# A change to a kernel

A Trainium2 kernel in raw Bass. Each change is traced through the code before it is run; then its result is given, and at the end why.

## The inputs

The reference program's inputs, by name, type and shape:

~~~text
L0_attn_x: float32 [4, 512, 128]
L0_attn_w_qkv: float32 [128, 384]
L0_attn_w_proj: float32 [128, 128]
L0_ffn_Wg: float32 [8, 128, 128]
L0_ffn_Wu: float32 [8, 128, 128]
L0_ffn_Wd: float32 [8, 128, 128]
L0_ffn_Wr: float32 [128, 8]
L0_ffn_temperature: float32 [1]
L1_attn_Wq: float32 [128, 128]
L1_attn_bq: float32 [128]
L1_attn_Wk: float32 [128, 128]
L1_attn_bk: float32 [128]
L1_attn_Wv: float32 [128, 128]
L1_attn_bv: float32 [128]
L1_attn_Wo: float32 [128, 128]
L1_attn_bo: float32 [128]
L1_ffn_router_w: float32 [32, 128]
L1_ffn_router_bias: float32 [32]
L1_ffn_gate_w: float32 [32, 128, 128]
L1_ffn_up_w: float32 [32, 128, 128]
L1_ffn_down_w: float32 [32, 128, 128]
L1_ffn_sgate_w: float32 [512, 128]
L1_ffn_sup_w: float32 [512, 128]
L1_ffn_sdown_w: float32 [128, 512]
~~~

## The kernel

This version passes the check below. Parts that the changes do not touch are left out, as marked.

~~~python
import math
from contextlib import ExitStack
import numpy as np
import concourse.bass as bass
from concourse import mybir
F32 = mybir.dt.float32
F32R = mybir.dt.float32r
U32 = mybir.dt.uint32
I32 = mybir.dt.int32
ALU = mybir.AluOpType
ACT = mybir.ActivationFunctionType
AX = mybir.AxisListType.X
P = 128
class Signal:
    def __init__(self, sem, step=1):
        self.sem, self.step, self.base = sem, step, 0
        self.inc = sem, step
    def __call__(self, n):
        return self.sem, self.base + n * self.step
    def ends(self, n):
        self.base += n * self.step
def build(nc, a, out):
    B, S, D = a["x"].shape
    T = B * S
    NT = T // P
    TB = S // P
    GW = 4 * P
    NG = T // GW
    PE, DVE, SCL, POOL, SP = nc.tensor, nc.vector, nc.scalar, nc.gpsimd, nc.sync
    with ExitStack() as ctx:
        def sb(name, shape, dt=F32, scope=ctx):
            return scope.enter_context(nc.sbuf_tensor(name, shape, dt))
        def signal(name, step=1):
            return Signal(ctx.enter_context(nc.semaphore(name)), step)
        banks = ctx.enter_context(nc.psum_tensor("banks", [P, 8, 512], F32))
        bank = [banks[:, n, :] for n in range(8)]
# ... lines 37 to 39 left out
        xn = rows_x[:, :, 0:D]
        xnT = sb("xnT", [P, T])
        ident = sb("ident", [P, P])
        ident2 = sb("ident2", [P, 64])
        headmask = sb("headmask", [P, 16])
# ... lines 45 to 47 left out
        ones, before = sb("ones", [P, P]), sb("before", [P, P])
# ... lines 49 to 75 left out
        wproj = load_small("wproj", [D, D], a["wproj"])
# ... lines 77 to 82 left out
        def constants():
# ... lines 84 to 114 left out
            for n in range(2):
                POOL.affine_select(out=upto[:, 32 * n:32 * n + 32], in_=ones[0:32, 0:32], compare_op=ALU.is_ge, fill=0.0,
                                   base=-n, pattern=[[1, 32]], channel_multiplier=-1).then_inc(*pool_const.inc)
# ... lines 118 to 132 left out
        def DV(instruction):
            instruction.then_inc(*dve_chain.inc)
            links["dve"] += 1
            DVE.wait_ge(*dve_chain(links["dve"]))
        def PO(instruction):
            instruction.then_inc(*pool_chain.inc)
            links["pool"] += 1
            POOL.wait_ge(*pool_chain(links["pool"]))
# ... lines 141 to 148 left out
        class Norm:
# ... lines 150 to 179 left out
            def copy(self, g):
                SCL.wait_ge(*self.transposed(g))
                SCL.copy(xnT[:, g * GW:(g + 1) * GW], bank[6][:, :]).then_inc(*xT_ready.inc)
# ... lines 183 to 187 left out
        x_high, x_low = sb("x_high", [P, T], F32R), sb("x_low", [P, T], F32R)
# ... lines 189 to 191 left out
                self.high, self.low = (sb(f"w_{n}{name}", [P, 2, P], F32R, scope) for n in ("high", "low"))
        kept = [Expert(f"{n}") for n in range(4)]
# ... lines 194 to 204 left out
        r_home = sb("r_home", [P, 4, NT, 32])
# ... lines 206 to 210 left out
        class FFN0:
            E = 8
# ... lines 213 to 278 left out
        NE, TOPK, SHARED = 32, 4, 4
        ROWS = P // 2
        PAIRS_OF_TILES = (T * TOPK // ROWS + NE) // 2
        QUADS = PAIRS_OF_TILES // 4
        SLOT, GOAL_WEIGHT, WEIGHT = slice(D, D + TOPK), slice(D + TOPK, ROW), slice(D + 2 * TOPK, ROW)
# ... lines 284 to 291 stand in the diff
            loaded = signal("routed_loaded", 16)
            w, scratch = sb("routed_w", [P, NE, 3 * P]), sb("routed_scratch", [P, 64 * P])
        routed = Routed()
        def parts_of(flat):
            taken = [0]
            def part(*shape):
                start = taken[0]
                taken[0] += math.prod(shape)
                piece = flat[:, start:taken[0]]
                return piece if len(shape) == 1 else piece.rearrange("p (a b) -> p a b", b=shape[1])
            return part
# ... lines 303 to 321 left out
        class Sorted:
# ... lines 323 to 344 left out
            def scalar_split(self, g):
                cols = slice(g * GW, (g + 1) * GW)
# ... lines 347 to 411 left out
            def vector_low(self, g):
                cols = slice(g * GW, (g + 1) * GW)
                DVE.wait_ge(*x_high_ready(self.splits + g + 1))
                DVE.tensor_tensor(x_low[:, cols], xnT[:, cols], x_high[:, cols], ALU.subtract).then_inc(*sorted_low_ready.inc)
            def tensor_logits(self, g):
# ... lines 417 to 421 left out
                for t in range(4):
                    cols = slice((4 * g + t) * P, (4 * g + t + 1) * P)
# ... lines 424 to 563 left out
                def sync_engine():
                    def load_rows(q):
                        for h in range(2):
                            SP.load(sp_register[8 * h:8 * h + 8], table[0:1, 1, h, 4 * q:4 * q + 8])
                    SP.wait_ge(*table_ready(1))
                    load_rows(0)
                    SP.wait_ge(*down_done(self.steps))
                    SP.wait_ge(*dispatched(4 * TOPK * NG))
                    for q in range(QUADS):
                        if q > 2:
                            SP.wait_ge(*quad(tT_mm, q - 3))
                            SP.wait_ge(*goal_ready(q - 2))
                        if q > 0 and q % 2 == 0:
                            load_rows(q)
                        for i in range(4):
                            for h in range(2):
                                row = SP.snap(sp_register[8 * h + 4 * (q % 2) + i], min_val=0, max_val=NE * T - ROWS)
                                SP.dma_start(tile[q % 3][ROWS * h:ROWS * h + ROWS, i, :], sorted_rows[bass.ds(row, ROWS), :]).then_inc(
                                    *(head_loaded if q == 0 and i > 1 else tile_loaded[q % 3]).inc)
                        if q == 3 and self.another:
                            load_experts(kept, a["ffn1_w"][0:4, :, :, :], 0)
                    for p in range(6):
                        SP.wait_ge(*returned[p](4 * len(range(p, QUADS, 6))))
                    for g in range(NG):
                        SP.dma_start(back[g].rearrange("p t n d -> p t (n d)"),
                                     expert_rows[g * TOPK * GW:(g + 1) * TOPK * GW, :].rearrange("(t p n) d -> p t (n d)", p=P, n=TOPK)
                                     ).then_inc(*back_loaded[g].inc)
# ... lines 591 to 884 left out
        def ffn0(updated, outer, norm, srt=None, following=None):
# ... lines 886 to 919 left out
            def sync_engine():
                if not first:
                    SP.wait_ge(*updated[-1])
                load_experts(fresh[0:4], a["ffn0_w"][known:known + 4, :, :, :], 0)
                if first:
                    load_x(2)
                    load_x(3)
                load_experts(fresh[4:8], a["ffn0_w"][4:8, :, :, :] if first else a["ffn1_w"][0:4, :, :, :], 1)
                if srt:
                    for c in range(8):
                        SP.dma_start(routed.w[:, 4 * c:4 * c + 4, :], a["ffn1_w"][4 + 4 * c:8 + 4 * c, :, :, :]
                                     .rearrange("e k c n -> k e (c n)")).then_inc(*routed.loaded.inc)
# ... lines 932 to 1015 left out
            def vector_engine():
                def split(g):
                    cols = slice(g * GW, (g + 1) * GW)
# ... lines 1019 to 1085 left out
            def tensor_engine():
                def gate_up(s):
# ... lines 1088 to 1090 left out
                    q, cols = s % 2, slice(g * GW, (g + 1) * GW)
# ... lines 1092 to 1157 left out
        H, HD, M = 16, 8, 64
        NK = H // 2
        R = S // M
        HALF = [slice(0, 64), slice(64, P)]
        res_done = signal("res_done")
        q_mm, k_mm, v_mm = signal("q_mm"), signal("k_mm"), signal("v_mm")
        q_ready, k_ready, v_ready = signal("q_ready"), signal("k_ready"), signal("v_ready")
        def attn0(updated, scope, norm):
            def own(name, shape):
# ... lines 1167 to 1180 stand in the diff
            K = [in_low(NK, M) for b in range(B)]
            KT = in_low(NK, M)
            E1 = [in_down(H * M) for p in range(2)]
            E1T = [own(f"E1T_{p}", [P, NK, P]) for p in range(2)]
# ... lines 1185 to 1221 stand in the diff
            bankY = bank[7], bank[6], bank[4], bank[5]
            bankW = bank[3], bank[5], bank[6], bank[7]
            def product(b):
                return banks[:, 2 * b:2 * b + 2, :].rearrange("p g (k c) -> p (g k) c", c=P)
# ... lines 1226 to 1232 left out
            def slot(i):
                return bank[4 + (i + i // 4) % 2]
            def slot_free(i):
                return yT_ready(i // 4) if i % 4 == 1 else e3t_ready(i - 2 + (i % 4 == 0))
# ... lines 1237 to 1253 stand in the diff
                    if b == 2:
                        norm.copy(NG - 1)
                    cols = slice(b * S, (b + 1) * S)
                    SCL.wait_ge(*q_mm(b + 1))
                    SCL.mul(qT[:, cols], bank[3 * (b % 2)][:, :], HD ** -0.5).then_inc(*q_ready.inc)
                    SCL.wait_ge(*v_mm(b + 1))
                    SCL.copy(v_sb[:, b * TB:(b + 1) * TB, :], bank[3 * (b % 2) + 2][:, :].rearrange("p (j d) -> p j d", d=D)).then_inc(*v_ready.inc)
# ... lines 1261 to 1267 left out
                def kernel2(n):
                    b, step = divmod(n, 4)
                    if step == 0 and b < B:
                        SCL.wait_ge(*k2_sub(b + 1))
                        SCL.activation(K[b][:, :, :], K[b][:, :, :], ACT.Exp).then_inc(*k2_exp.inc)
                    elif step == 2 and b < B:
# ... lines 1274 to 1276 left out
                        SCL.copy(KT[:, :, :], pv(bank[6])).then_inc(*KT_ready.inc)
                def evict3(i):
                    if not by_dve(i):
# ... lines 1280 to 1282 left out
                        SCL.copy(E3T[i % 8], slot(i)[:, :]).then_inc(*t3_act.inc)
                def evict_yT(q):
                    SCL.wait_ge(*yT_mm(q + 1))
                    SCL.copy(yT[:, q, :], bank[4 + q % 2][:, 0:P]).then_inc(*yT_ready.inc)
                for n in range(NI // 2 + 3):
# ... lines 1288 to 1293 left out
                    if 0 < n <= NI // 2:
                        evict3(2 * n - 2)
                        evict3(2 * n - 1)
                SCL.wait_ge(*y_ready(B))
# ... lines 1298 to 1332 stand in the diff
                def evict_k(b):
                    DVE.wait_ge(*k_mm(b + 1))
                    DVE.tensor_copy(kT[:, b * S:(b + 1) * S], bank[3 * (b % 2) + 1][:, :]).then_inc(*k_ready.inc)
                def sums(b, src, lm, ready):
                    DVE.wait_ge(*ready(b + 1))
                    return DVE.tensor_reduce(out=lm[:, b, :], in_=src[:, b * S:(b + 1) * S].rearrange("p (m r) -> p m r", r=R),
                                             axis=AX, op=ALU.add)
                def q_landmarks(b):
                    sums(b, qT, qlm, q_ready)
                def k_landmarks(b):
                    sums(b, kT, klm, k_ready).then_inc(*lm_sum.inc)
                    DVE.wait_ge(*lm_sum(b + 1))
                    for lm in (qlm, klm):
                        last = DVE.tensor_scalar(lm[:, b, :], lm[:, b, :], 1.0 / R, None, ALU.mult)
                    last.then_inc(*lm_ready.inc)
                def by_heads(b, half):
                    DVE.wait_ge(*lm_ready(b + 1))
# ... lines 1350 to 1352 left out
                    if half:
                        last.then_inc(*QB_ready.inc)
# ... lines 1355 to 1368 left out
                DVE.wait_ge(*attn0_const(1))
# ... lines 1370 to 1373 left out
                def kernel2(n):
# ... lines 1375 to 1386 left out
                    elif step == 1:
# ... lines 1388 to 1390 left out
                        DVE.tensor_tensor(kc[:, :, :], kc[:, :, :], m8(s2[:, :]), ALU.mult).then_inc(*k2_ready.inc)
                    elif step == 2:
                        DVE.wait_ge(*ksum_mm(b + 1))
                        DV(DVE.tensor_reduce(out=rden[:, b, :], in_=pv(bank2), axis=AX, op=ALU.max))
                        DVE.reciprocal(rden[:, b, :], rden[:, b, :]).then_inc(*rden_ready.inc)
                def evict3(i):
                    if by_dve(i):
# ... lines 1398 to 1400 left out
                        DVE.tensor_copy(E3T[i % 8], slot(i)[:, :]).then_inc(*t3_dve.inc)
# ... lines 1402 to 1417 left out
                DVE.wait_ge(*e3_ready(NI))
                DV(DVE.reciprocal(s3[:, :, :], s3[:, :, :]))
                for b in range(B):
                    DVE.wait_ge(*y_mm(b + 1))
                    for j in range(2):
                        yj = bankY[b][:, j * P:(j + 1) * P].rearrange("p (g j h d) -> p g j h d", j=2, h=2, d=HD)
                        for h, r in enumerate(HALF):
                            last = DVE.tensor_tensor(A[b][r, j:NK:2, M:TC], yj[r, :, j, h, :],
                                                     s3[r, b, j:NK:2].unsqueeze(2).broadcast_to([64, 4, HD]), ALU.mult)
                    last.then_inc(*y_ready.inc)
# ... lines 1428 to 1491 stand in the diff
                    cols = slice(b * S, (b + 1) * S)
                    bq, bk, bv = (bank[3 * (b % 2) + n] for n in range(3))
                    PE.wait_ge(*norm.ready(b))
                    if b == 1:
# ... lines 1496 to 1499 left out
                    if b > 1:
                        PE.wait_ge(*q_ready(b - 1))
                        PE.wait_ge(*k_ready(b - 1))
                        PE.wait_ge(*v_ready(b - 1))
                    PE.matmul(bq[:, :], wqkv[:, 0:D], xnT[:, cols], start=True, stop=True).then_inc(*q_mm.inc)
                    PE.matmul(bk[:, :], wqkv[:, D:2 * D], xnT[:, cols], start=True, stop=True).then_inc(*k_mm.inc)
# ... lines 1506 to 1510 left out
                PE.wait_ge(*q_ready(B))
                PE.wait_ge(*k_ready(B))
                PE.wait_ge(*v_ready(B))
                def scores3(i):
                    b, k, rows = item(i)
                    if i % NK == 0:
                        PE.wait_ge(*QB_ready(b + 1))
                    if i > 3:
                        PE.wait_ge(*e3_ready(i - 3))
                    PE.matmul(bank[i % 4][:, :], Qp(b, k)[rows], kT[rows, b * S:(b + 1) * S], start=True, stop=True).then_inc(*s3_mm.inc)
# ... lines 1521 to 1554 left out
                def values3(q):
                    PE.wait_ge(*e3t_ready(4 * q + 2))
                    PE.wait_ge(*e3t_ready(4 * q + 3))
                    for j in range(TB):
                        for i in range(4 * q, 4 * q + 4):
                            b, k, rows = item(i)
# ... lines 1561 to 1582 left out
                def times(b, X, cols, done):
                    for k in range(NK):
                        for r in HALF:
                            c = k % 4 * P
# ... lines 1587 to 1680 stand in the diff
            def own(name, shape):
                return sb(name, shape, F32, inner)
            NW = 2 * S // P - 1
            HALVES = [range(0, NW, 2), range(1, NW, 2)]
# ... lines 1685 to 1691 left out
            qT, kT = ([own(f"{n}{p}", [P, S]) for p in range(2)] for n in ("qT1", "kT1"))
# ... lines 1693 to 1695 left out
            done = [res_done(b + 1) for b in range(B)]
# ... lines 1697 to 1784 left out
            def vector_engine():
# ... lines 1786 to 1788 left out
                def maximum(b, h):
                    k = len(HALVES[h])
                    DVE.wait_ge(*sc_mm(2 * b + h + 1))
                    DVE.tensor_reduce(out=mw[:, b, WA * h:WA * h + k], in_=bank[h][:, 0:k * P].rearrange("p (w c) -> p w c", c=P),
                                      axis=AX, op=ALU.max, negate=True).then_inc(*mw_ready.inc)
# ... lines 1794 to 1799 left out
                def residual(b):
                    xs = x[:, b * TB:(b + 1) * TB, :]
                    DVE.wait_ge(*po_mm(b + 1))
                    DVE.tensor_tensor(xs, bank[6][:, :].rearrange("p (j d) -> p j d", d=D), xs, ALU.add).then_inc(*res_done.inc)
# ... lines 1804 to 1854 left out
            def tensor_engine():
# ... lines 1856 to 1897 left out
                def output(b):
                    PE.wait_ge(*(norm.ready(b + 1) if b + 1 < B else srt.norm.ready(b - 1)))
                    PE.matmul(bank[6][:, :], ones[:, :], bo_row[:, :].unsqueeze(1).broadcast_to([P, TB, D]), start=True, stop=False,
                              skip_group_check=True)
                    PE.wait_ge(*oT_ready(b + 1))
                    for j in range(TB):
                        last = PE.matmul(bank[6][:, j * P:(j + 1) * P], oT[b % 2][:, j * P:(j + 1) * P], wo1[:, :], start=False,
                                         stop=j == TB - 1, skip_group_check=True)
                    last.then_inc(*po_mm.inc)
# ... lines 1907 to 1961 left out
            for signal_of_b in (q_mm, k_mm, q_ready, k_ready, res_done):
                signal_of_b.ends(B)
            for signal_of_half in (v_mm, v_ready):
                signal_of_half.ends(2 * B)
# ... lines 1966 to 1972 stand in the diff
            one = Sorted("0", scope, norms[3], NG, 32, 3, 9, True)
            ffn0(updated, scope, norms[2], srt=one)
        with ExitStack() as scope:
            two = Sorted("1", scope, norms[5], 0, 0, 0, 0, False)
            attn1(one, scope, norms[4], two)
        stored = signal("stored", 16)
        o = out.rearrange("b (t p) d -> p (b t) d", p=P)
        for g in range(NG):
            two.vector_sum(g)
            SP.wait_ge(*two.combined[g])
            SP.dma_start(o[:, 4 * g:4 * g + 4, :], x[:, 4 * g:4 * g + 4, :]).then_inc(*stored.inc)
        SP.wait_ge(*stored(NG))
_X = "x wqkv wproj Wr temp WrT rbias Wq Wk Wv Wo bq bk bv bo ffn0_w ffn1_w".split()
def kernel(**inputs):
# ... lines 1987 to 1992 left out
    rows = lambda w: w.reshape(4, P, w.shape[1])
# ... lines 1994 to 2015 left out
~~~

## The check

Each version is built for the chip and then run in the instruction-level simulator with its race detector on. The run must end, and the outputs must be finite and agree with the reference within bounds. A version can fail by a data race, a semaphore race, a deadlock, NaN or inf, wrong values, a read of memory that it has not written, or a refusal by the build. The simulator fills memory that was never written with NaN and refuses most reads of bytes that still belong to an earlier tile.

## Change 1, to the kernel above

~~~diff
--- before.py
+++ after.py
@@ -284,8 +284,8 @@
         sorted_rows = nc.dram_tensor("sorted_rows", (NE * T, ROW), F32, kind="Internal").ap()
         expert_rows = nc.dram_tensor("expert_rows", (TOPK * T + 4 * QUADS * P, D), F32, kind="Internal").ap()
         zeroed = signal("zeroed", 16)
-        def clear_sorted_rows():
-            for c in range(NE * T // (16 * P)):
+        def clear_sorted_rows(chunks):
+            for c in chunks:
                 SP.dma_start(sorted_rows[c * 16 * P:(c + 1) * 16 * P, :].rearrange("(p r) w -> p r w", r=16),
                              zeros[:, :].unsqueeze(1).broadcast_to([P, 16, ROW])).then_inc(*zeroed.inc)
         class Routed:
@@ -1167,14 +1167,21 @@
                 return sb(name, shape, F32, scope)
             in_high, in_low, in_down = (parts_of(flat) for flat in (
                 routed.scratch[:, :], routed.w[:, 0:20, :].rearrange("p e c -> p (e c)"), routed.w[:, 20:NE, :].rearrange("p e c -> p (e c)")))
-            qT, kT = own("qT", [P, T]), in_high(T)
+            qT, kT = r_home[:, :, :, :].rearrange("p a t e -> p (a t e)"), in_high(T)
             v_sb = in_high(NT, D)
             klm, qlm = in_low(B, M), in_low(B, M)
-            QB, KB = in_high(B, H * M), own("KB", [P, B, H * M])
-            m1 = [own(f"m1_{p}", [P, NK]) for p in range(2)]
-            r1 = own("r1", [P, NK, 2])
+            QB = in_high(B, H * M)
+            GH, STACK = 32, 96
+            NG4, MAXROWS = P // GH, slice(STACK, STACK + H)
+            qS = sb("qS", [STACK + H, NG4, T], F32R, scope)
+            KS = [home[0:STACK + H, n * H * M:(n + 1) * H * M] for home in (x_high, x_low) for n in range(2)]
+            KL = [kept[b].w[0:STACK, 0:2, :].rearrange("p c n -> p (c n)") for b in range(B)]
+            k_high, k_low = xn[:, 0:2, :], xn[:, 2:4, :]
+            hm4 = own("hm4", [STACK, 4])
+            mrow = own("mrow", [P, 4, P])
             E3 = sg + hT
-            yT = own("yT", [P, 2 * B, P])
+            yT = xnT[:, 0:2 * B * P].rearrange("p (n c) -> p n c", c=P)
+            svT = [xnT[:, (2 + p) * GW:(3 + p) * GW] for p in range(2)]
             PAIRS = (0, 2, 4, 6, 1, 3, 5, 7)
             m3, s3 = own("m3", [P, B, NK]), own("s3", [P, B, NK])
             m2, s2, rden = own("m2", [P, NK]), own("s2", [P, NK]), own("rden", [P, B, NK])
@@ -1185,37 +1192,59 @@
             TC = M + HD
             A, Q = ([in_low(NK, TC) for b in range(B)] for n in ("A", "Q"))
             y = [A[b][:, :, M:TC] for b in range(B)]
-            A_part = [in_down(NK, M) for b in range(B)]
+            staged = [in_down(GW) for n in range(4)]
+            A_part = [t.rearrange("p (k m) -> p k m", m=M) for t in staged]
+            staged = [t.bitcast(F32R) for t in staged]
             y_part = [own(f"y_part{b}", [P, NK, HD]) for b in range(B)]
             E3T = [half for e in [t[:, :, :].rearrange("p k c -> p (k c)") for t in E1T] + [t[:, :] for t in E1]
                    for half in (e[:, 0:GW], e[:, GW:2 * GW])]
             scaled = E1T + [e[:, :].rearrange("p (k c) -> p k c", c=P) for e in E1]
-            WC = 2 * HD + 2
-            WB = own("WB", [P, B, NK, WC])
-            sv = [own(f"sv{p}", [P, D]) for p in range(2)]
-            svT = [own(f"svT{p}", [P, D]) for p in range(2)]
+            E1T2 = [E3T, [flat[:, n * GW:(n + 1) * GW] for flat in (kT, v_sb[:, :, :].rearrange("p t d -> p (t d)")) for n in range(4)]]
+            late = parts_of(QB[:, :, :].rearrange("p b c -> p (b c)"))
+            WV, OS, REP, R1 = (late(n) for n in (B * NK * GH, NK * GH, 4 * P, P))
+            WV = WV.rearrange("p (b k c) -> p b k c", b=B, c=GH)
+            OS, REP = OS.rearrange("p (k c) -> p k c", c=GH), REP.rearrange("p (s f) -> p s f", f=P)
             def m8(ap2):
                 return ap2.unsqueeze(2).broadcast_to([P, NK, M])
             def pv(b):
                 return b[:, :].rearrange("p (k m) -> p k m", m=M)
             attn0_const = signal("attn0_const")
             def attn0_constants():
-                PO(POOL.memset(WB[:, :, :, :], 0.0))
-                PO(POOL.memset(WB[0:64, :, :, 2 * HD:2 * HD + 1], 1.0))
-                POOL.memset(WB[64:P, :, :, 2 * HD + 1:WC], 1.0).then_inc(*attn0_const.inc)
-                POOL.wait_ge(*attn0_const(1))
-            lm_sum, lm_ready, QB_ready, KB_ready = (signal(n) for n in ("lm_sum", "lm_ready", "QB_ready", "KB_ready"))
+                for n in range(3):
+                    PO(POOL.tensor_copy(hm4[GH * n:GH * n + GH, :], headmask[GH * n:GH * n + GH, 4 * n:4 * n + 4]))
+                POOL.memset(mrow[:, :, :], 0.0).then_inc(*attn0_const.inc)
+            def late_constants():
+                POOL.wait_ge(*k2_mm(B))
+                POOL.wait_ge(*s3_mm(NI))
+                PO(POOL.memset(WV[:, :, :, :], 0.0))
+                PO(POOL.memset(OS[:, :, :], 0.0))
+                PO(POOL.memset(REP[:, :, :], 1.0))
+                for k in range(NK):
+                    for h, r in enumerate(HALF):
+                        for c in (2 * k + h, 2 * k + h + H):
+                            last = POOL.memset(OS[r, k, c:c + 1], 1.0)
+                PO(last)
+                PO(POOL.affine_select(out=REP[:, :, :], in_=REP[:, :, :], compare_op=ALU.is_ge, fill=0.0,
+                                      base=0, pattern=[[8 * GH, 4], [1, P]], channel_multiplier=-8))
+                POOL.affine_select(out=REP[:, :, :], in_=REP[:, :, :], compare_op=ALU.is_ge, fill=0.0,
+                                   base=7, pattern=[[-8 * GH, 4], [-1, P]], channel_multiplier=8).then_inc(*late_const.inc)
+            lm_sum, lm_ready, QB_ready, late_const = (signal(n) for n in ("lm_sum", "lm_ready", "QB_ready", "late_const"))
+            q_split, k_split, KS_ready = signal("q_split"), signal("k_split"), signal("KS_ready")
+            q_stacked, k_stacked = [signal(f"q_stacked{b}", 16) for b in range(B)], signal("k_stacked", 16)
             s3_mm, m3_ready, e3_ready, t3_mm = signal("s3_mm"), signal("m3_ready"), signal("e3_ready"), signal("t3_mm")
             t3_act, t3_dve, yT_mm, yT_ready, y_mm = (signal(n) for n in ("t3_act", "t3_dve", "yT_mm", "yT_ready", "y_mm"))
             k2_mm, k2_sub, k2_exp, k2_ready = signal("k2_mm"), signal("k2_sub"), signal("k2_exp"), signal("k2_ready")
             ksum_mm, kt_mm, rden_ready, KT_ready = signal("ksum_mm"), signal("kt_mm"), signal("rden_ready"), signal("KT_ready")
             kk_mm, A_ready, y_ready = signal("kk_mm"), signal("A_ready"), signal("y_ready")
-            AA_mm, QQ_mm = ([signal(f"{n}{b}") for b in range(B)] for n in ("AA_mm", "QQ_mm"))
-            Q_ready, next_ready = ([signal(f"{n}{b}") for b in range(B)] for n in ("Q_ready", "next_ready"))
-            scaled_ready, part_ready = ([signal(f"{n}{b}") for b in range(B)] for n in ("scaled_ready", "part_ready"))
+            AA_mm, QQ_mm, Q_ready, next_ready, scaled_ready, part_ready = (
+                signal(n) for n in ("AA_mm", "QQ_mm", "Q_ready", "next_ready", "scaled_ready", "part_ready"))
+            def turn(signal_of_turn, n, b):
+                return signal_of_turn(B * (n - 1) + b + 1)
             W_mm, W_ready = signal("W_mm"), signal("W_ready")
-            s1_mm, e1_in, e1_ready, t1_mm, t1_ready = (signal(n) for n in ("s1_mm", "e1_in", "e1_ready", "t1_mm", "t1_ready"))
-            sv_mm, sv_ready, svT_mm, svT_ready, pr_mm = (signal(n) for n in ("sv_mm", "sv_ready", "svT_mm", "svT_ready", "pr_mm"))
+            s1_mm, m1_ready, mT_mm, mT_ready = (signal(n) for n in ("s1_mm", "m1_ready", "mT_mm", "mT_ready"))
+            sT_mm, e1_ready, sv_mm, total_ready = (signal(n) for n in ("sT_mm", "e1_ready", "sv_mm", "total_ready"))
+            rep_mm, svT_ready, pr_mm = (signal(n) for n in ("rep_mm", "svT_ready", "pr_mm"))
+            values_out = signal("values_out")
             NI = B * NK
             Qp = lambda b, k: QB[:, b, k * 2 * M:(k + 1) * 2 * M]
             bank2 = bank[7]
@@ -1237,17 +1266,46 @@
             def pool_engine():
                 norm.power(NG - 1)
                 attn0_constants()
-                hm = headmask[:, :].unsqueeze(2).broadcast_to([P, H, M])
                 for b in range(B):
-                    POOL.wait_ge(*lm_ready(b + 1))
-                    POOL.tensor_tensor(KB[:, b, :].rearrange("p (h m) -> p h m", m=M),
-                                       klm[:, b, :].unsqueeze(1).broadcast_to([P, H, M]), hm, ALU.mult).then_inc(*KB_ready.inc)
-                    POOL.wait_ge(*KB_ready(b + 1))
+                    high, low = staged[2 * (b % 2):2 * (b % 2) + 2]
+                    POOL.wait_ge(*q_ready(b + 1))
+                    if b > 1:
+                        POOL.wait_ge(*q_stacked[b - 2](12))
+                    PO(POOL.tensor_copy(high, qT[:, b * S:(b + 1) * S]))
+                    POOL.tensor_tensor(low, qT[:, b * S:(b + 1) * S], high, ALU.subtract).then_inc(*q_split.inc)
+                POOL.wait_ge(*lm_ready(B))
+                k4 = klm[:, :, :].rearrange("p (a b) m -> p a (b m)", a=2)
+                PO(POOL.tensor_copy(k_high.bitcast(F32R), k4))
+                POOL.tensor_tensor(k_low.bitcast(F32R), k4, k_high, ALU.subtract).then_inc(*k_split.inc)
+                POOL.wait_ge(*k_split(1))
+                for b in range(B):
+                    PO(POOL.tensor_copy(KS[b][MAXROWS, :].rearrange("p (h m) -> p h m", m=M),
+                                        ident[MAXROWS, MAXROWS].unsqueeze(2).broadcast_to([H, H, M])))
+                POOL.wait_ge(*k_stacked(12 * B))
+                for b in range(B):
+                    POOL.tensor_tensor(KS[b][0:STACK, :].rearrange("p (g j m) -> p g j m", g=NG4, m=M),
+                                       KL[b].rearrange("p (g m) -> p g m", m=M).unsqueeze(2).broadcast_to([STACK, NG4, 4, M]),
+                                       hm4[:, :].unsqueeze(1).unsqueeze(3).broadcast_to([STACK, NG4, 4, M]), ALU.mult).then_inc(*KS_ready.inc)
+                late_constants()
                 for n in range(5):
                     for b in range(B):
-                        POOL.wait_ge(*scaled_ready[b](n + 1))
+                        POOL.wait_ge(*turn(scaled_ready, n + 1, b))
                         POOL.tensor_tensor(A_part[b][:, :, :], scaled[b][:, :, 0:M], scaled[b][:, :, M:2 * M],
-                                           ALU.add).then_inc(*part_ready[b].inc)
+                                           ALU.add).then_inc(*part_ready.inc)
+            def sync_engine():
+                for b in range(B):
+                    high, low = staged[2 * (b % 2):2 * (b % 2) + 2]
+                    SP.wait_ge(*q_split(b + 1))
+                    for n, part in enumerate((high, high, low)):
+                        for g in range(NG4):
+                            SP.dma_start(qS[GH * n:GH * n + GH, g, b * S:(b + 1) * S].bitcast(F32), part[GH * g:GH * g + GH, :].bitcast(F32)).then_inc(*q_stacked[b].inc)
+                SP.wait_ge(*k_split(1))
+                for n, part in enumerate((k_high, k_low, k_high)):
+                    for g in range(NG4):
+                        for b in range(B):
+                            SP.dma_start(KL[b][GH * n:GH * n + GH, M * g:M * g + M],
+                                         part[GH * g:GH * g + GH, b // 2, M * (b % 2):M * (b % 2) + M]).then_inc(*k_stacked.inc)
+                clear_sorted_rows(range(NE // 2, NE))
             def scalar_engine():
                 SCL.wait_ge(*smalls)
                 for b in range(B):
@@ -1298,35 +1356,38 @@
                 for n in range(5):
                     for b in range(B):
                         if n:
-                            SCL.wait_ge(*next_ready[b](n))
+                            SCL.wait_ge(*turn(next_ready, n, b))
                         SCL.mul(scaled[b][:, :, 0:M], A[b][:, :, 0:M], 0.84375)
                     for b in range(B):
-                        SCL.wait_ge(*Q_ready[b](n + 1))
-                        SCL.mul(scaled[b][:, :, M:2 * M], Q[b][:, :, 0:M], -0.6875).then_inc(*scaled_ready[b].inc)
-                def exp1(t):
-                    for h in range(2):
-                        SCL.wait_ge(*e1_in(2 * t + h + 1))
-                        e = E1[t % 2][:, h * 512:(h + 1) * 512]
-                        SCL.activation(e, e, ACT.Exp).then_inc(*e1_ready.inc)
-                def evict1(t):
-                    for h in range(2):
-                        SCL.wait_ge(*t1_mm(2 * t + h + 1))
-                        if t > 1:
-                            SCL.wait_ge(*sv_mm(t - 1))
-                        SCL.copy(E1T[t % 2][:, 4 * h:4 * h + 4, :],
-                                 bank[3 + h][:, :].rearrange("p (k t) -> p k t", t=P)).then_inc(*t1_ready.inc)
-                def evict_sv(t):
-                    SCL.wait_ge(*svT_mm(t + 1))
-                    if t > 1:
-                        SCL.wait_ge(*pr_mm(t - 1))
-                    SCL.copy(svT[t % 2][:, :], bank[6][:, 0:P]).then_inc(*svT_ready.inc)
-                for n in range(NT + 3):
-                    if n < NT:
-                        exp1(n)
-                    if 0 < n <= NT:
-                        evict1(n - 1)
-                    if n > 2:
-                        evict_sv(n - 3)
+                        SCL.wait_ge(*turn(Q_ready, n + 1, b))
+                        SCL.mul(scaled[b][:, :, M:2 * M], Q[b][:, :, 0:M], -0.6875).then_inc(*scaled_ready.inc)
+                def rows_of_maxima(b, half):
+                    SCL.wait_ge(*mT_mm(2 * b + half + 1))
+                    if b:
+                        SCL.wait_ge(*sT_mm(NK * b))
+                    cols = slice(half * 2 * P, (half + 1) * 2 * P)
+                    SCL.copy(qS[MAXROWS, :, b * S + cols.start:b * S + cols.stop],
+                             bank[7][MAXROWS, cols].unsqueeze(1).broadcast_to([H, NG4, 2 * P])).then_inc(*mT_ready.inc)
+                def exp1(b, i):
+                    SCL.wait_ge(*sT_mm(NK * b + i + 1))
+                    if b > 1:
+                        SCL.wait_ge(*sv_mm(2 * (b - 2) + i // 4 + 1))
+                    SCL.activation(E1T2[b % 2][PAIRS[i]], bank[3 + i % 2][:, :], ACT.Exp).then_inc(*e1_ready.inc)
+                def evict_values(b):
+                    SCL.wait_ge(*sv_mm(2 * b + 2))
+                    if b > 1:
+                        SCL.wait_ge(*pr_mm(b - 1))
+                    SCL.copy(svT[b % 2], bank[5][:, :]).then_inc(*values_out.inc)
+                rows_of_maxima(0, 0)
+                rows_of_maxima(0, 1)
+                for b in range(B):
+                    for i in range(NK):
+                        exp1(b, i)
+                        if b and i == 1:
+                            evict_values(b - 1)
+                        if b + 1 < B and i in (5, 7):
+                            rows_of_maxima(b + 1, (i - 5) // 2)
+                evict_values(B - 1)
             def vector_engine():
                 DVE.wait_ge(*smalls)
                 hm = headmask[:, :].unsqueeze(2).broadcast_to([P, H, M])
@@ -1428,64 +1489,72 @@
                 DVE.wait_ge(*y_ready(B))
                 def combine(out, in0, scalar, in1, op1):
                     return DVE.scalar_tensor_tensor(out=out, in0=in0, scalar=scalar, in1=in1, op0=ALU.mult, op1=op1)
-                def softmax1(t, h):
-                    i = 2 * t + h
+                def maxima(i):
+                    b, t, h = i // 8, i // 2 % 4, i % 2
                     DVE.wait_ge(*s1_mm(i + 1))
-                    if t > 1:
-                        DVE.wait_ge(*t1_mm(2 * t - 2))
-                    DV(DVE.tensor_reduce(out=m1[h][:, :], in_=pv(bank[i % 3]), axis=AX, op=ALU.max))
-                    DVE.tensor_tensor(E1[t % 2][:, h * 512:(h + 1) * 512].rearrange("p (k m) -> p k m", m=M),
-                                      pv(bank[i % 3]), m8(m1[h][:, :]), ALU.subtract).then_inc(*e1_in.inc)
+                    if b:
+                        DVE.wait_ge(*mT_mm(2 * (b - 1) + t // 2 + 1))
+                    DVE.tensor_reduce(out=mrow[:, t, STACK + 8 * h:STACK + 8 * h + 8], in_=pv(bank[i % 2]), axis=AX, op=ALU.max,
+                                      negate=True).then_inc(*m1_ready.inc)
                 for n in range(6):
                     for b in range(B):
-                        DVE.wait_ge(*AA_mm[b](n + 1))
+                        DVE.wait_ge(*turn(AA_mm, n + 1, b))
                         combine(Q[b][:, :, 0:M], A[b][:, :, 0:M], -3.5, product(b)[:, :, 0:M], ALU.add)
                         combine(Q[b][:, :, M:TC], y[b], 3.5, product(b)[:, :, M:TC], ALU.subtract)
                         combine(y_part[b][:, :, :], y[b], 13 / 2.75, product(b)[:, :, M:TC],
-                                ALU.subtract).then_inc(*Q_ready[b].inc)
+                                ALU.subtract).then_inc(*Q_ready.inc)
                     for b in range(B):
-                        DVE.wait_ge(*QQ_mm[b](n + 1))
+                        DVE.wait_ge(*turn(QQ_mm, n + 1, b))
                         if n < 5:
-                            DVE.wait_ge(*part_ready[b](n + 1))
+                            DVE.wait_ge(*turn(part_ready, n + 1, b))
                             combine(A[b][:, :, 0:M], product(b)[:, :, 0:M], -0.25, A_part[b][:, :, :], ALU.add)
-                        DVE.wait_ge(*Q_ready[b](n + 1))
+                        DVE.wait_ge(*turn(Q_ready, n + 1, b))
                         combine(y[b], y_part[b][:, :, :], 2.75, product(b)[:, :, M:TC],
-                                ALU.add).then_inc(*next_ready[b].inc)
-                        DVE.wait_ge(*next_ready[b](n + 1))
+                                ALU.add).then_inc(*next_ready.inc)
+                        DVE.wait_ge(*turn(next_ready, n + 1, b))
                         if n == 5 and b in (1, 2):
-                            softmax1(0, b - 1)
+                            maxima(b - 1)
                 def evict_w(b):
                     DVE.wait_ge(*W_mm(b + 1))
+                    w = bankW[b][:, :].rearrange("p (j i m) -> p j i m", i=2, m=M)
                     for h, r in enumerate(HALF):
-                        last = DVE.scalar_tensor_tensor(
-                            out=WB[r, b, :, HD * h:HD * h + HD], in0=bankW[b][r, :].rearrange("p (k m) -> p k m", m=M)[:, :, M - HD:M],
-                            scalar=0.25 ** 6, in1=rden[r, b, :].unsqueeze(2).broadcast_to([64, NK, HD]), op0=ALU.mult, op1=ALU.mult)
+                        for i in range(2):
+                            c = 16 * i + HD * h
+                            last = DVE.scalar_tensor_tensor(
+                                out=WV[r, b, i:NK:2, c:c + HD], in0=w[r, :, i, M - HD:M],
+                                scalar=0.25 ** 6, in1=rden[r, b, i:NK:2].unsqueeze(2).broadcast_to([64, 4, HD]), op0=ALU.mult, op1=ALU.mult)
                     last.then_inc(*W_ready.inc)
+                def reciprocals(b):
+                    DVE.wait_ge(*sv_mm(2 * b + 2))
+                    DVE.reciprocal(R1[:, :], bank[2][:, 0:P]).then_inc(*total_ready.inc)
+                def divide1(b):
+                    DVE.wait_ge(*rep_mm(b + 1))
+                    DVE.wait_ge(*values_out(b + 1))
+                    DVE.tensor_tensor(svT[b % 2], svT[b % 2], bank[6][:, :], ALU.mult).then_inc(*svT_ready.inc)
+                def residual(b):
+                    xb = x[:, b * TB:(b + 1) * TB, :]
+                    DVE.wait_ge(*pr_mm(b + 1))
+                    DVE.tensor_tensor(xb, bank[2][:, :].rearrange("p (j d) -> p j d", d=D), xb, ALU.add).then_inc(*res_done.inc)
+                DVE.wait_ge(*late_const(1))
                 evict_w(0)
-                softmax1(1, 0)
-                def divide1(t):
-                    o = bank[5][:, 0:NK * WC].rearrange("p (k c) -> p k c", c=WC)
-                    DVE.wait_ge(*sv_mm(t + 1))
-                    if t > 1:
-                        DVE.wait_ge(*svT_mm(t - 1))
-                    DV(DVE.reciprocal(r1[:, :, :], o[:, :, 2 * HD:WC]))
-                    DVE.tensor_tensor(sv[t % 2][:, :].rearrange("p (k h d) -> p k h d", h=2, d=HD),
-                                      o[:, :, 0:2 * HD].rearrange("p k (h d) -> p k h d", d=HD),
-                                      r1[:, :, :].unsqueeze(3).broadcast_to([P, NK, 2, HD]), ALU.mult).then_inc(*sv_ready.inc)
-                def residual(t):
-                    DVE.wait_ge(*pr_mm(t + 1))
-                    DVE.tensor_tensor(x[:, t, :], bank[7][:, 0:D], x[:, t, :], ALU.add).then_inc(*res_done.inc)
-                for n in range(1, NT + 4):
-                    if n < NT:
-                        if n > 1:
-                            softmax1(n, 0)
-                        softmax1(n, 1)
-                    if n < B:
-                        evict_w(n)
-                    if 1 < n <= NT + 1:
-                        divide1(n - 2)
-                    if n > 3:
-                        residual(n - 4)
+                maxima(2)
+                evict_w(1)
+                maxima(3)
+                evict_w(2)
+                maxima(4)
+                evict_w(3)
+                for i in range(5, 8):
+                    maxima(i)
+                for b in range(B + 1):
+                    for i in range(8):
+                        if b + 1 < B:
+                            maxima(8 * (b + 1) + i)
+                        if b and i == 1:
+                            reciprocals(b - 1)
+                        if b and i == 3:
+                            divide1(b - 1)
+                        if b and i == 5:
+                            residual(b - 1)
             def tensor_engine():
                 PE.wait_ge(*smalls)
                 for b in range(B):
@@ -1587,94 +1656,137 @@
                             last = PE.matmul(bank[2 * b + k // 4][r, c + cols.start:c + cols.stop], X[r, k, 0:M], X[r, k, cols],
                                              start=True, stop=True)
                     last.then_inc(*done.inc)
-                def scores1(t, h):
-                    i = 2 * t + h
-                    if i < 3:
-                        PE.wait_ge(*next_ready[i // 2](6))
-                        PE.wait_ge(*KB_ready(1))
+                def scores1(i):
+                    b, t, h = i // 8, i // 2 % 4, i % 2
+                    if i < 2:
+                        PE.wait_ge(*turn(next_ready, 6, 0))
                     else:
-                        PE.wait_ge(*e1_in(i - 2))
-                    if t % TB == 0 and h == 0:
-                        PE.wait_ge(*KB_ready(t // TB + 1))
-                    PE.matmul(bank[i % 3][:, :], qT[:, t * P:(t + 1) * P], KB[:, t // TB, h * 512:(h + 1) * 512],
-                              start=True, stop=True).then_inc(*s1_mm.inc)
+                        PE.wait_ge(*m1_ready(i - 1))
+                    if i % 8 == 0:
+                        PE.wait_ge(*KS_ready(b + 1))
+                        PE.wait_ge(*q_stacked[b](12))
+                    rows = slice(b * S + t * P, b * S + (t + 1) * P)
+                    for g in (2 * h, 2 * h + 1):
+                        last = PE.matmul(bank[i % 2][:, (g % 2) * 4 * M:(g % 2 + 1) * 4 * M], qS[0:STACK, g, rows],
+                                         KS[b][0:STACK, 4 * M * g:4 * M * (g + 1)], start=True, stop=True)
+                    last.then_inc(*s1_mm.inc)
                 for n in range(6):
                     for b in range(B):
                         if n == 0:
                             PE.wait_ge(*y_ready(b + 1 if b < 2 else B))
                         else:
-                            PE.wait_ge(*next_ready[b](n))
-                        times(b, A[b], slice(0, TC), AA_mm[b])
+                            PE.wait_ge(*turn(next_ready, n, b))
+                        times(b, A[b], slice(0, TC), AA_mm)
                     for b in range(B):
                         if n == 5 and b > 1:
-                            scores1(0, b - 2)
-                        PE.wait_ge(*Q_ready[b](n + 1))
-                        times(b, Q[b], slice(0, TC), QQ_mm[b])
+                            scores1(b - 2)
+                        PE.wait_ge(*turn(Q_ready, n + 1, b))
+                        times(b, Q[b], slice(0, TC), QQ_mm)
                 def landmark_values(b):
-                    PE.wait_ge(*next_ready[min(b + 1, B - 1)](6))
+                    PE.wait_ge(*turn(next_ready, 6, min(b + 1, B - 1)))
                     for k in range(NK):
                         for r in HALF:
                             last = PE.matmul(bankW[b][r, k * M:(k + 1) * M], K[b][r, k, :], A[b][r, k, HD:TC], start=True, stop=True)
                     last.then_inc(*W_mm.inc)
+                def turn_maxima(b, half):
+                    PE.wait_ge(*m1_ready(8 * b + 4 * half + 4))
+                    if b == half == 0:
+                        PE.wait_ge(*W_ready(B))
+                    else:
+                        PE.wait_ge(*mT_ready(2 * b + half))
+                    for t in (2 * half, 2 * half + 1):
+                        last = PE.transpose(bank[7][:, t * P:(t + 1) * P], mrow[:, t, :], ident[:, :])
+                    last.then_inc(*mT_mm.inc)
+                def scores_turned(b, i):
+                    g = NK * b + i
+                    k = PAIRS[i]
+                    if i == 0:
+                        PE.wait_ge(*mT_ready(2 * b + 2))
+                    if g > 1:
+                        PE.wait_ge(*e1_ready(g - 1))
+                    PE.matmul(bank[3 + i % 2][:, :], KS[b][:, 2 * M * k:2 * M * (k + 1)], qS[:, k // 2, b * S:(b + 1) * S],
+                              start=True, stop=True).then_inc(*sT_mm.inc)
+                def values1(b, c):
+                    PE.wait_ge(*e1_ready(NK * b + 4 * c + 4))
+                    if b and c == 0:
+                        PE.wait_ge(*values_out(b))
+                        PE.wait_ge(*res_done(b))
+                    e1 = E1T2[b % 2]
+                    for j in range(4):
+                        PE.matmul(bank[5][GH * j:GH * j + GH, :], WV[:, b, 2 * j + c, :], e1[2 * j + c], start=c == 0, stop=c == 1)
+                    for j in range(4):
+                        for n in range(4):
+                            last = PE.matmul(bank[2][GH * n:GH * n + GH, 0:P], OS[:, 2 * j + c, :], e1[2 * j + c][:, n * P:(n + 1) * P],
+                                             start=c == j == 0, stop=c == 1 and j == 3)
+                    last.then_inc(*sv_mm.inc)
+                def spread1(b):
+                    PE.wait_ge(*total_ready(b + 1))
+                    for n in range(4):
+                        last = PE.matmul(bank[6][:, n * P:(n + 1) * P], REP[:, n, :], R1[:, :], start=True, stop=True)
+                    last.then_inc(*rep_mm.inc)
+                def output(b):
+                    PE.wait_ge(*svT_ready(b + 1))
+                    for j in range(TB):
+                        last = PE.matmul(bank[2][:, j * P:(j + 1) * P], svT[b % 2][:, j * P:(j + 1) * P], wproj[:, :], start=True, stop=True)
+                    last.then_inc(*pr_mm.inc)
                 landmark_values(0)
-                scores1(1, 0)
-                def transpose1(t):
-                    PE.wait_ge(*e1_ready(2 * t + 2))
-                    if t == 0:
-                        PE.wait_ge(*W_ready(1))
-                    for h in range(2):
-                        if t:
-                            PE.wait_ge(*t1_ready(2 * t - 1 + h))
-                        for k in range(4):
-                            last = PE.transpose(bank[3 + h][:, k * P:(k + 1) * P], E1[t % 2][:, (4 * h + k) * P:(4 * h + k + 1) * P], ident[:, :])
-                        last.then_inc(*t1_mm.inc)
-                def values1(t):
-                    b = t // TB
-                    PE.wait_ge(*t1_ready(2 * t + 2))
-                    if t:
-                        PE.wait_ge(*sv_ready(t))
-                    else:
-                        PE.wait_ge(*W_ready(2))
-                    for k in range(NK):
-                        last = PE.matmul(bank[5][:, k * WC:(k + 1) * WC], E1T[t % 2][:, k, :], WB[:, b, k, :], start=True, stop=True)
-                    last.then_inc(*sv_mm.inc)
-                def transpose_sv(t):
-                    PE.wait_ge(*sv_ready(t + 1))
-                    if t:
-                        PE.wait_ge(*svT_ready(t))
-                    else:
-                        PE.wait_ge(*W_ready(3))
-                    PE.transpose(bank[6][:, 0:P], sv[t % 2][:, :], ident[:, :]).then_inc(*svT_mm.inc)
-                def output(t):
-                    PE.wait_ge(*svT_ready(t + 1))
-                    if t:
-                        PE.wait_ge(*res_done(t))
-                    else:
-                        PE.wait_ge(*W_ready(B))
-                    PE.matmul(bank[7][:, 0:D], svT[t % 2][:, :], wproj[:, :], start=True, stop=True).then_inc(*pr_mm.inc)
-                for n in range(1, NT + 4):
-                    if n < NT:
-                        if n > 1:
-                            scores1(n, 0)
-                        scores1(n, 1)
-                    if n < B:
-                        landmark_values(n)
-                    if 0 < n <= NT:
-                        transpose1(n - 1)
-                    if 1 < n <= NT + 1:
-                        values1(n - 2)
-                    if 2 < n <= NT + 2:
-                        transpose_sv(n - 3)
-                    if n > 3:
-                        output(n - 4)
+                scores1(2)
+                landmark_values(1)
+                scores1(3)
+                landmark_values(2)
+                scores1(4)
+                landmark_values(3)
+                for i in range(5, 8):
+                    scores1(i)
+                turn_maxima(0, 0)
+                turn_maxima(0, 1)
+                for b in range(B + 1):
+                    ahead = 8 * (b + 1) if b + 1 < B else None
+                    if b < B:
+                        scores_turned(b, 0)
+                        scores_turned(b, 1)
+                    if ahead:
+                        scores1(ahead)
+                        scores1(ahead + 1)
+                    if b:
+                        values1(b - 1, 1)
+                    if b < B:
+                        scores_turned(b, 2)
+                        scores_turned(b, 3)
+                    if ahead:
+                        scores1(ahead + 2)
+                        scores1(ahead + 3)
+                    if b:
+                        spread1(b - 1)
+                    if b < B:
+                        scores_turned(b, 4)
+                    if ahead:
+                        scores1(ahead + 4)
+                        scores1(ahead + 5)
+                        turn_maxima(b + 1, 0)
+                    if b < B:
+                        scores_turned(b, 5)
+                    if b:
+                        output(b - 1)
+                    if b < B:
+                        scores_turned(b, 6)
+                    if ahead:
+                        scores1(ahead + 6)
+                        scores1(ahead + 7)
+                    if b < B:
+                        scores_turned(b, 7)
+                        values1(b, 0)
+                    if ahead:
+                        turn_maxima(b + 1, 1)
+            sync_engine()
             pool_engine()
             scalar_engine()
             vector_engine()
             tensor_engine()
-            done = [res_done(TB * (b + 1)) for b in range(B)]
+            done = [res_done(b + 1) for b in range(B)]
             for signal_of_b in (q_mm, k_mm, v_mm, q_ready, k_ready, v_ready):
                 signal_of_b.ends(B)
-            res_done.ends(NT)
+            res_done.ends(B)
             return done
         def attn1(earlier, outer, norm, srt):
             inner = outer.enter_context(ExitStack())
@@ -1966,7 +2078,7 @@
         constants()
         with ExitStack() as scope:
             updated = ffn0([s(1) for s in x_loaded], scope, norms[0], following=norms[1])
-        clear_sorted_rows()
+        clear_sorted_rows(range(NE // 2))
         with ExitStack() as scope:
             updated = attn0(updated, scope, norms[1])
         with ExitStack() as scope:
~~~

### Trace

1. The hunks, in order.
- `clear_sorted_rows(chunks)`: takes a range; `sorted_rows`, `zeroed`.
- Buffers: `qT` moves into `r_home`; new `qS` [112, 4, T] F32R; `KS` in `x_high`/`x_low`; `KL` in `kept[b].w`; `k_high`/`k_low` in `xn`; `hm4`, `mrow`; `yT`, `svT` in `xnT`.
- `staged` aliases `A_part`; `E1T2[1]` aliases `kT`, `v_sb`; `WV`, `OS`, `REP`, `R1` alias `QB`; per-batch signals merge through `turn`; `q_stacked[b]`, `k_stacked` step 16.
- `pool_engine` splits q and k and builds `KS`; new `sync_engine`.
- Scalar: `rows_of_maxima`, `exp1`, `evict_values`; banks 7, 3/4, 5.
- Vector: `maxima`, `evict_w`, `reciprocals`, `divide1`, `residual`; banks 0/1, `bankW` (3, 5, 6, 7), 2, 6.
- Tensor: `scores1`, `turn_maxima`, `scores_turned`, `values1`, `spread1`, `output`; `res_done.ends(B)`.
- Main: half of the clearing moves into `attn0`.

2. Sizes. `bank[..][:, :]` (512 columns) fills `qT[:, cols]`, so S = 512, TB = 4, D = 128. `bankY` has four entries, so B = 4, T = 2048, NT = 16. `r_home` holds 4·16·32 = 2048 columns, matching T. The old clearing count is 32·2048/(16·128) = 32 = NE; `range(16)` plus `range(16, 32)` covers the same chunks. `late` takes 1024 + 256 + 512 + 128 = 1920 of 4096 columns. `qS` costs 4·2048·4 = 32 KiB against about 29 KiB removed (`qT` 8, `KB` 16, `yT` 4, `WB` 2.25 and `sv`/`svT` 2 give 32.25, less `mrow` 2); the total cannot be formed.

3. q split. Are `staged` slots reused safely? Trip b = 2 reuses `staged[0:2]` after `POOL.wait_ge(*q_stacked[0](12))`: 3·4 = 12 DMAs, 192, the full count. Each batch has its own semaphore. `k_stacked(12 * B)` is 48 DMAs, also the full count. Within a trip `PO` orders `high` before `low`. Closed.

4. `staged` as `A_part`. The DMAs of trips 2 and 3 read `staged[0:4]` and signal `q_stacked[2]`, `q_stacked[3]`. The later writer is `POOL.tensor_tensor(A_part[b]..., ALU.add)` in the n loop. Does anything order that write after those reads?
- POOL waits on `q_stacked[b - 2]` only for b = 2, 3, so only on `q_stacked[0]` and `[1]`.
- POOL then waits on `lm_ready`, `k_split`, `k_stacked(48)`, `k2_mm`, `s3_mm`, `scaled_ready`.
- `k_stacked` DMAs are issued on SP after the q DMAs, but the Trainium skill's page "DMA: Bandwidth & Descriptors" states that completion is not first-in first-out per issuing engine, and a single DMA with 32 partitions is spread over engines with nothing ordering DMAs across them. That page allows that an earlier descriptor on the same engine's queue has finished reading when a later one completes; that is a per-engine statement and the kernel has no semaphore expressing it.
- The other waiter on `q_stacked[2]`, `[3]` is `scores1` at `i % 8 == 0`, that is i = 16 and 24, after the whole n loop on PE. Only `scores1(0)` and `(1)` fall inside n = 5, and they wait on `q_stacked[0]`.
- SP's `q_split(b + 1)` waits order DMA issue only, not completion.
So the first write of `A_part[0]` (`staged[0]`, read by the b = 2 DMAs) at n = 0 has no semaphore path from `q_stacked[2]`; likewise `A_part[1..3]`. The printed scalar and vector code carries no wait on these new signals, and left-out lines are unchanged and cannot name them. This is an unordered write after a DMA read, present on every schedule as a missing edge.

5. `yT` in `xnT[:, 0:1024]`. `evict_yT` writes after `yT_mm`; PE ran all q/k/v matmuls and waited on `q_ready(B)`, `k_ready(B)`, `v_ready(B)` before, so the reads of `xnT` are complete. `svT` is columns 1024..2048, written later still. Closed by those waits.

6. `KS` and `KL`. `KS[b][MAXROWS]` is copied from `ident[96:112, 96:112]`, partitions equal on both sides. `hm4[32n:32n+32]` takes `headmask[.., 4n:4n+4]`: feature p of block n belongs to head p//8, local head (p%32)//8, the intended mask. `KS_ready(b + 1)` counts Pool instructions in order; the MAXROWS copies are `PO`-chained before them. Whether earlier users of `x_high`, `x_low`, `kept` and `xn` are finished is decided in left-out lines. `k_high` in `xn[:, 0:4, :]` is written after `lm_ready(B)`, which follows `norm.ready(3)` through `k_mm`. The F32R operands on Pool and the `bitcast` DMAs: the Trainium skill says only that a float32r DMA destination casts, and `bitcast(F32)` avoids that on SP.

7. `late_constants`. `WV..REP` overwrite `QB` after `k2_mm(B)` and `s3_mm(NI)`, the PE readers. The `OS` memsets follow the `PO` of the zero fill and touch distinct columns. `PO(last)` closes them; `late_const` orders `evict_w`. Closed.

8. `turn`. `turn(s, n, b)` = 4(n−1)+b+1; producers run n outer, b inner on a single engine each. n = 6, b = 3 gives 24, the last count. One incrementing engine per signal, so no ambiguity.

9. Banks 0/1. `scores1(0)` waits for `next_ready` turn (6,0): batch 0's product in banks 0 and 1 is read. `scores1(i)` waits `m1_ready(i − 1)`, the reduce of i − 2 on the same bank. `mrow` rewrite for b ≥ 1 waits `mT_mm(2(b−1)+t//2+1)`. Closed.

10. Bank 7. `turn_maxima(0,0)` waits `W_ready(B)`; `(0,1)` waits `mT_ready(1)`; `(1,0)` waits `mT_ready(2)`. The scalar read of each half is complete before the next write. `qS[MAXROWS]` rows are distinct from the DMA rows 0..95.

11. Banks 3/4, 5, 2, 6. `scores_turned` g waits `e1_ready(g − 1)`. `values1(b,0)` waits `values_out(b)` and `res_done(b)`. `evict_values` reads bank 5 while `reciprocals` reads bank 2. `output(b)` follows `svT_ready`, after `reciprocals` on DVE. `spread1(b)` follows `total_ready(b+1)`, issued after `divide1(b−1)`. Groups in banks 5 and 2 are split by quadrant, each opened once. `R1` rewrite follows `divide1(b−1)`'s wait on `rep_mm`. `OS` columns 2k+h and +16 fill all 32 rows, so the reciprocals are finite.

12. Deadlock check, b = 0: PE `values1(0,0)` needs `e1_ready(4)`; `res_done(1)` for `values1(1,0)` comes at DVE trip 1, i = 5, after `maxima(21)`, whose `scores1(21)` precedes `output(0)`. `turn_maxima(1,0)` needs `m1_ready(12)`, available. No cycle.

13. Weighing. The one open fault is step 4: Pool's writes to `A_part` against the reads by the `q_stacked[2]` and `[3]` DMAs, with no wait between them. A build refusal over the F32R operands or space is possible but not shown by the printed lines. The forecast is a data race.

Verdict before the run: it fails with a data race (chance of passing: 22 in 100).

### Result

The version passed the check. It also gave the right result on a Trainium2 chip.

## Why change 1 passed

A near version failed with a data race:

~~~text
PsumBankConflict: PSUM bank conflict (core 0): PE WRITE(banks) and the earlier Activation READ(banks) both use PSUM bank 7, partitions 96-127, and nothing orders them: the earlier instruction is Activation instruction #322 and engine PE is only synchronized with Activation instructions through #321.
Prior Instruction I-2093 : ACT TensorCopy wait:S[mT_mm]>=1 out=[dt.float32r@qS_set+786432:[[8192, 16], [2048, 4], [1, 256]]] in=[dt.float32@banks_set+396800:[[4096, 16], [0, 4], [1, 256]]]  update:S[mT_ready]++1
[cut]
~~~

From that version to this one:

~~~diff
--- before.py
+++ after.py
@@ -1693,6 +1693,6 @@
                     if b == half == 0:
                         PE.wait_ge(*W_ready(B))
-                    elif b:
-                        PE.wait_ge(*mT_ready(2 * (b - 1) + half + 1))
+                    else:
+                        PE.wait_ge(*mT_ready(2 * b + half))
                     for t in (2 * half, 2 * half + 1):
                         last = PE.transpose(bank[7][:, t * P:(t + 1) * P], mrow[:, t, :], ident[:, :])
@@ -1723,6 +1723,5 @@
                     PE.wait_ge(*total_ready(b + 1))
                     for n in range(4):
-                        rows = slice(GH * n, GH * n + GH)
-                        last = PE.matmul(bank[6][:, n * P:(n + 1) * P], REP[rows, n, :], R1[rows, :], start=True, stop=True)
+                        last = PE.matmul(bank[6][:, n * P:(n + 1) * P], REP[:, n, :], R1[:, :], start=True, stop=True)
                     last.then_inc(*rep_mm.inc)
                 def output(b):
~~~

The tightest place is PSUM bank 7. `turn_maxima` transposes one half of `mrow` into 256 columns of it, and `rows_of_maxima` copies a half out on ScalarE from partitions 96 to 111.

The deciding rule is in the Trainium skill's page "PSUM — Partial Sum Buffer": two engines on one bank and one 32-partition quadrant collide even at disjoint columns. The message agrees, naming "bank 7, partitions 96-127".

In the near version `elif b:` left `turn_maxima(0, 1)` with no `mT_ready` wait. The prior instruction I-2093 waits on `mT_mm>=1`, so it is `rows_of_maxima(0, 0)`, reading columns 0 to 255. The PE write is cut from the message. By the code it is `turn_maxima(0, 1)`, writing columns 256 to 511: every later PE write follows `scores_turned(0, 0)`, which waits for `mT_ready(2)`.

The line `PE.wait_ge(*mT_ready(2 * b + half))` closes this: 1 for (0, 1), 2 for (1, 0), 7 for (3, 1), always the preceding copy. The second hunk, in `spread1`, is not part of this fault: it concerns PE writes to bank 6 alone, where four 32-row matmuls on different row tiles become matmuls over all 128 rows.

The passing version keeps the reuse of `staged` as `A_part` that the trace called a race. Pool writes `A_part` only after `POOL.wait_ge(*k_stacked(12 * B))`, and those DMAs follow the q DMAs on SP. By the page "DMA: Bandwidth & Descriptors" that wait covers the q DMAs too. A version without it was not run.

The trace in hindsight. Step 4 went wrong: "This is an unordered write after a DMA read". It applied "completion is not first-in first-out per issuing engine" without counting engines, and dismissed the per-engine guarantee.

The DMA page it cited says each engine's semaphore increment lands only after every earlier write from that engine. Its counterexample is a later DMA on one engine. Here `part[GH * g:GH * g + GH, ...]` and both destinations span 32 partitions, so the 48 q DMAs and the 48 k DMAs each use all 16 engines. `k_stacked(12 * B)` is the full 768. Each engine's last increment therefore follows its q writes, which follow their reads of `staged`. This is likely also why the detector stayed silent; no message shows that.

Step 10 closed bank 7 correctly. Step 2's "about 29 KiB" should be 32.25 − 2 = 30.25. Step 4 also says that `scores1(0)` and `(1)` both wait on `q_stacked[0]`; only `scores1(0)` does, and `scores1(1)` follows it on PE. Step 6 places `k_high` in `xn[:, 0:4, :]`; it is `xn[:, 0:2, :]`, and `k_low` is `xn[:, 2:4, :]`. Step 13's forecast rested on step 4 alone and fell with it.

To carry over. When a buffer read by DMAs is overwritten after a full-count wait on later DMAs from the same queue, count the engines of both sets before calling a race. When halves of one PSUM bank pass between PE and another engine, check the wait per bank and quadrant, first trip included.
